# A change to a kernel

A Trainium2 kernel in raw Bass. Each change is traced through the code before it is run; then its result is given, and at the end why.

## The inputs

From the reference program:

~~~python
kernel_name = 'mk_seq_preln_d1_jaxref_r4_c6da50'
_drawn_inputs = setup_inputs
def setup_inputs(seed: int=0):
    np.random.seed(seed)
    _w = jnp.asarray
    def _L0_attn_setup():
        import jax, jax.numpy as jnp
        import numpy as np
        B, T, D = (4, 1024, 256)
        HD = 64
        H = D // HD
        C = 64
        key = jax.random.key(seed)
        k1, k2, k3 = jax.random.split(key, 3)
        out = jax.random.normal(k1, (B, T, D), jnp.float32)
        W_write = jax.random.normal(k2, (D, D), jnp.float32) * 0.03
        W_read = jax.random.normal(k3, (D, D), jnp.float32) * 0.03
        decay = jnp.full((H,), 4.6, jnp.float32)
        log_alpha = jnp.log(jnp.full((H,), 0.03, jnp.float32))
        return {'out': out, 'W_write': W_write, 'W_read': W_read, 'decay': decay, 'log_alpha': log_alpha}
    _L0_attn_in = _L0_attn_setup()
    def _L0_ffn_setup():
        import jax, jax.numpy as jnp
        import numpy as np
        NUM_EXPERTS = 8
        TOP_K = 2
        key = jax.random.key(seed)
        ks = jax.random.split(key, 6)
        B, S, D, F = (2, 512, 256, 1024)
        E = NUM_EXPERTS
        sd = 1.0 / np.sqrt(D)
        sf = 1.0 / np.sqrt(F)
        return {'x': jax.random.normal(ks[0], (B, S, D), dtype=jnp.float32), 'gate_w': jax.random.normal(ks[1], (E, D), dtype=jnp.float32) * sd, 'w1': jax.random.uniform(ks[2], (F, E, D), dtype=jnp.float32, minval=-sd, maxval=sd), 'b1': jax.random.uniform(ks[3], (E, F), dtype=jnp.float32, minval=-sd, maxval=sd), 'w2': jax.random.uniform(ks[4], (D, E, F), dtype=jnp.float32, minval=-sf, maxval=sf), 'b2': jax.random.uniform(ks[5], (E, D), dtype=jnp.float32, minval=-sf, maxval=sf)}
    _L0_ffn_in = _L0_ffn_setup()
    _d = {'L0_attn_out': _L0_attn_in['out'], 'L0_attn_W_write': _L0_attn_in['W_write'], 'L0_attn_W_read': _L0_attn_in['W_read'], 'L0_attn_decay': _L0_attn_in['decay'], 'L0_attn_log_alpha': _L0_attn_in['log_alpha'], 'L0_ffn_gate_w': _L0_ffn_in['gate_w'], 'L0_ffn_w1': _L0_ffn_in['w1'], 'L0_ffn_b1': _L0_ffn_in['b1'], 'L0_ffn_w2': _L0_ffn_in['w2'], 'L0_ffn_b2': _L0_ffn_in['b2']}
    _x0 = _d['L0_attn_out']
    _d['L0_attn_out'] = jax.random.normal(jax.random.fold_in(jax.random.key(seed), 1), (2, 2048, 256), dtype=_x0.dtype)
    del _x0
    return _d
def setup_inputs(seed=0):
    import zlib
    import numpy as np
    out = dict(_drawn_inputs(seed))
    spreads = {'L0_attn_decay': (4.599999904632568, 0.2), 'L0_attn_log_alpha': (-3.5065579414367676, 0.2)}
    factors = {'L0_ffn_b1': 8.0, 'L0_ffn_b2': 8.0}
    for name, (base, spread) in spreads.items():
        noise = np.random.default_rng([zlib.crc32(name.encode()), seed]).standard_normal(out[name].shape)
        drawn = base * np.exp(spread * noise) if base else spread * noise
        out[name] = jnp.asarray(drawn.astype(out[name].dtype))
    for name, factor in factors.items():
        out[name] = (out[name] * factor).astype(out[name].dtype)
    return out
~~~

## The kernel

This version passes the check below. Parts that the changes do not touch are left out, as marked.

~~~python
from contextlib import ExitStack
import numpy as np
import concourse.bass as bass
from concourse import mybir
F32 = mybir.dt.float32
F16 = mybir.dt.float16
BF16 = mybir.dt.bfloat16
I32 = mybir.dt.int32
U32 = mybir.dt.uint32
ALU = mybir.AluOpType
ACT = mybir.ActivationFunctionType
AX = mybir.AxisListType
P = 128
B, T, D = 2, 2048, 256
H, HD = 4, 64
E, F = 8, 1024
KD = D // P
MF = F // P
NCH = T // P
TOK = B * T
EPS = 1e-5
TILE = 256
# ... lines 23 to 29 stand in the diff
NPIECE = E * 4
EW = 4 * 2 * PIECE
HIGH_LOW = ((0, 0), (0, 1), (1, 0))
# ... lines 33 to 44 stand in the diff
def constants():
    c = np.zeros((P, NCONST), np.float32)
    p = np.arange(P)[:, None]
    f = np.arange(P)[None, :]
    def put(name, value):
        a, w = CONST[name]
        c[:, a:a + w] = value
# ... lines 52 to 58 left out
    q = np.arange(2 * NCH)[None, :]
    put("token", (q % 2) * T + (q // 2) * P + p)
    put("padtoken", TOK + 2 * p + np.arange(2)[None, :])
# ... lines 62 to 68 stand in the diff
        def sb(name, shape, dt=F32):
            return ctx.enter_context(nc.sbuf_tensor(name, shape, dt))
        def sem(name):
            return ctx.enter_context(nc.semaphore(name))
        sent = nc.dram_tensor("sent_rows", (E * CAP, ROW), F32, kind="Internal").ap()
        sent16 = sent.bitcast(F16)
        x_rows = x.rearrange("b t d -> (b t) d")
        weights = sb("weights", [P, (NPIECE + 1) * PIECE])
        halves = weights[:].bitcast(F16)
        consts = sb("consts", [P, NCONST])
        def const_of(name, rows=P):
            a, w = CONST[name]
            return consts[0:rows, a:a + w]
        ident = const_of("ident")
        before = const_of("before")
# ... lines 84 to 98 left out
        minus_half = sb("minus_half", [P, 1])
        warm = sb("warm", [P, 1])
        zcol = sb("zcol", [P, B * KD, 1])
# ... lines 102 to 115 stand in the diff
        def carve(words):
            a = at[0]
            at[0] += words
            assert at[0] <= ARENA, at[0]
            return arena[:, a:a + words]
# ... lines 121 to 138 left out
        at[0] = 0
        tile_rows = carve(2 * 4 * TILE // 2).rearrange("p (s w) -> p s w", s=2)
        tileT = carve(2 * 4 * TILE // 2).rearrange("p (s w) -> p s w", s=2)
# ... lines 142 to 150 stand in the diff
        small_at = [0]
        tiny = sb("tiny", [P, 180])
        def small(w, dt=F32):
# ... lines 154 to 177 left out
        psum = ctx.enter_context(nc.psum_tensor("psum", [P, 8, 512], F32))
# ... lines 179 to 182 left out
        ps_logit = psum[:, 1, 0:B * E].rearrange("p (b e) -> p b e", b=B)
        ps_val = psum[:, 2, :].rearrange("p (b d) -> p b d", b=2)
        ps_score = psum[:, 3:5, :].rearrange("p s (b w) -> p s b w", b=2)
# ... lines 186 to 193 stand in the diff
        gate_in = sem("gate_in")
        setup_act = sem("setup_act")
        setup_dve = sem("setup_dve")
        setup_pool = sem("setup_pool")
        x_in = [sem(f"x_in{s}") for s in range(2)]
        w_first = [sem(f"w_first{n}") for n in range(PEEL1 - 1)]
        w_in = [sem(f"w_in{s}") for s in range(2)]
        row_out = [sem(f"row_out{s}") for s in range(2)]
        x1_out = [sem(f"x1_out{s}") for s in range(2)]
        zrow_out = sem("zrow_out")
        S = {n: sem(n) for n in (
# ... lines 205 to 208 left out
            "mT_ps", "mT_done", "logit_ps", "logit_done", "top_done", "top_at_done", "shifted_done", "exp_done",
            "pick_done", "mask_done", "esum_done", "rsum_done", "masked_done", "rank_ps", "slots_done",
            "picked_done", "slot_i_done", "base_done", "gates_done", "token_done", "whi_done", "wlo_done")}
# ... lines 212 to 224 stand in the diff
        def is_int(n):
            return isinstance(n, int)
        def active(n, lag):
            return not is_int(n) or 0 <= n - lag < NCH
        def reached(eng, name, n):
            if not is_int(n) or n >= 0:
                eng.wait_ge(S[name], n + 1)
        def plainly(eng, *waits):
            for s, v in waits:
                if not is_int(v) or v > 0:
                    eng.wait_ge(s, v)
            if any(not is_int(v) for s, v in waits):
                eng.sem_inc(carrier[eng is nc.gpsimd], 1)
        def loaded(eng, slot_sem, n, par, each=16):
            if not is_int(n) or n >= 0:
                eng.wait_ge(slot_sem, (n - par) * (each // 2) + each)
# ... lines 241 to 249 left out
        def stored(eng):
            for s in range(2):
                eng.wait_ge(x1_out[s], 16 * NCH // 2)
            eng.wait_ge(zrow_out, 16)
# ... lines 254 to 264 left out
        def splits(n):
            if not is_int(n):
                return [n + 14]
            if 1 <= n < PEEL1:
                return list(range(first_load(n - 1), first_load(n)))
# ... lines 270 to 280 stand in the diff
                reached(sp, "res_done", n - 2)
                reached(sp, "xn_done", n - 2)
                sp.dma_start(xt[:, par], both(x_rows, n)).then_inc(x_in[par], 16)
            for src, dst in ((decay, gam), (log_alpha, alphas)):
                sp.dma_start(dst[:, 0:H], src.rearrange("(a h) -> a h", a=1).to_broadcast([P, H])).then_inc(decay_in, 16)
            load_x(0, 0)
            sp.dma_start(consts[:], const).then_inc(const_in, 16)
            load_x(1, 1)
            for i, src in enumerate((w_write, w_read)):
                sp.dma_start(proj_words[:, i], src.rearrange("p k d -> p (k d)")).then_inc(proj_in, 16)
            sp.dma_start(gateT[:], gate_w).then_inc(gate_in, 16)
            sp.dma_start(b1T[:], b1).then_inc(gate_in, 16)
            def load_piece(j, par):
# ... lines 294 to 296 left out
                sp.dma_start(dst, src).then_inc(w_in[par], 16)
            def step(n, par):
# ... lines 299 to 312 left out
                if is_int(n) and n in (4, 5):
# ... lines 314 to 317 left out
                    if n == 5:
                        sp.wait_ge(setup_pool, 3)
                        sp.dma_start(out[TOK:TOK + TILE, :].rearrange("(p c) d -> p (c d)", c=2),
                                     zrow).then_inc(zrow_out, 16)
                if is_int(n) and n == NCH + 1:
                    sp.wait_ge(early_done, 1)
                    sp.wait_ge(row_out[0], 64 * 6)
                    sp.wait_ge(row_out[1], 64 * 5)
# ... lines 326 to 329 left out
                if active(n, 3):
                    m = n - 3
                    reached(sp, "x1_done", m)
                    if active(n, 1):
                        reached(sp, "res_done", m + 2)
# ... lines 335 to 351 stand in the diff
            step(NCH + 2, 0)
            for name in ("val_ps", "score_ps"):
                reached(sp, name, NCH - 1)
            load_bias(0)
# ... lines 356 to 365 stand in the diff
        def _(pool):
            pool.memset(minus_half[:], -0.5).then_inc(setup_pool, 1)
            pool.memset(zcol[:], 0.0)
            pool.memset(state[:], 0.0)
            for part in range(2):
# ... lines 371 to 375 left out
            def step(n, par):
                for lag, moments, ve, rs, shift, got, mid, end, last, used, ago in (
# ... lines 378 to 381 left out
                    if active(n, lag):
# ... lines 383 to 385 left out
                        pool.tensor_scalar(shift, moments[:, :, 0], -1.0, None, ALU.mult).then_inc(S[mid], 1)
# ... lines 387 to 392 left out
                if active(n, 5):
# ... lines 394 to 399 left out
                    pool.tensor_copy(row[:, mp, :, ROW - 1].bitcast(I32), src).then_inc(S["token_done"], 1)
                    plainly(pool, *((S[name], m + 1) for name in
                                    ("token_done", "lo_done", "hi_done", "gates_done", "slot_i_done")))
                    for b in range(B):
                        for k in range(2):
                            at_bk = slot_i[:, mp, 2 * b + k:2 * b + k + 1]
                            pool.indirect_dma_start(
                                out=sent, out_offset=bass.IndirectOffsetOnAxis(ap=at_bk, axis=0),
                                in_=row[:, mp, b, :], in_offset=None).then_inc(row_out[mp], 16)
# ... lines 409 to 411 left out
            def add(i):
                if i == 0:
                    pool.wait_ge(x1_out[0], 16 * 6)
                    pool.wait_ge(x1_out[1], 16 * 5)
                if i == NE:
# ... lines 417 to 432 stand in the diff
            a.activation(gam[:], gam[:], ACT.Exp, scale=-1.0).then_inc(setup_act, 1)
            a.wait_ge(setup_dve, 2)
# ... lines 435 to 437 left out
            for h in range(H):
                a.activation(decayM[:, h % 2, h // 2, :], const_of("gap"), ACT.Exp, scale=lng[:, h:h + 1],
                             bias=alphas[:, h:h + 1])
            a.activation(decayK[:], lng[:, 0:H], ACT.Exp, scale=const_of("left")).then_inc(setup_act, 1)
            a.wait_ge(setup_dve, 6)
            for k in range(KD):
                a.activation(decayQ[:, k, :], const_of("index"), ACT.Exp, scale=lng[:, H + k:H + k + 1],
                             bias=alphas[:, H + k:H + k + 1]).then_inc(setup_act, 1)
            a.activation(decayC[:], lng[:, H:H + KD], ACT.Exp, scale=float(P)).then_inc(setup_act, 1)
            a.wait_ge(setup_act, 6)
            def split_high(j, n, par):
                if not is_int(j):
                    a.wait_ge(w_in[par], 8 * (j - 22 + par) + 16)
                    a.sem_inc(carrier_act, 1)
# ... lines 452 to 455 left out
                to, frm = j * (2 * PIECE), (j + 1) * PIECE
                to = halves[:, to:to + PIECE] if is_int(to) else halves[:, bass.ds(to, PIECE)]
# ... lines 458 to 475 left out
            def normalise(m, s):
# ... lines 477 to 479 left out
                for b in range(B):
                    last = a.activation(xm[:, s, b], res_of(m)[:, b], ACT.Identity, scale=rs2[:, b:b + 1],
                                        bias=shift2[:, b:b + 1])
                last.then_inc(S["xm_done"], 1)
            def step(n, par):
# ... lines 485 to 508 left out
                if active(n, 1):
# ... lines 510 to 512 left out
                    for h in range(H):
                        d = slice(h * HD, (h + 1) * HD)
                        last = a.activation(keys[:, 1 - par, :, d], xn[:, 1 - par, :, d], ACT.Copy,
                                            scale=decayK[:, h:h + 1])
# ... lines 517 to 527 left out
                if active(n, 0):
                    reached(a, "shift1_done", n)
                    reached(a, "xT_ps", n - 2)
                    for b in range(B):
                        last = a.activation(xn[:, par, b], xt[:, par, b], ACT.Identity, scale=rs1[par][:, b:b + 1],
                                            bias=shift1[par][:, b:b + 1])
# ... lines 534 to 536 left out
                if active(n, 2):
# ... lines 538 to 543 left out
                    a.activation(readsT[:, 0, 1 - par, :, :, 0:1].rearrange("p b k t -> p (b k) t"),
                                 ps_read[:, :, :, P - 1:P].rearrange("p b k t -> p (b k) t"),
                                 ACT.Copy).then_inc(S["read_done"], 1)
                if active(n, 3):
                    normalise(n - 3, 1 - par)
                if active(n, 0):
                    reached(a, "gain1_done", n)
                    loaded(a, x1_out[par], n - 4, par)
                    for b in range(B):
                        last = a.activation(res_of(n)[:, b], xt[:, par, b], ACT.Identity, scale=gain1[par][:, b:b + 1],
# ... lines 554 to 598 stand in the diff
            v.tensor_scalar(gam[:], gam[:], 1.0, None, ALU.add).then_inc(setup_dve, 1)
            v.wait_ge(setup_dve, 1)
            v.reciprocal(gam[:], gam[:]).then_inc(setup_dve, 1)
            for got, table in ((1, alphas), (2, lng)):
                v.wait_ge(setup_act, got)
                for side in range(2):
                    rows = slice(side * HD, (side + 1) * HD)
                    v.tensor_copy(table[rows, H:H + KD],
                                  table[rows, 0:H].rearrange("p (k s) -> p k s", s=2)[:, :, side]).then_inc(setup_dve, 1)
            v.memset(ones16[:], 1.0).then_inc(setup_dve, 1)
            v.wait_ge(const_in, 16)
            v.tensor_copy(base[:], const_of("region")).then_inc(setup_dve, 1)
            v.tensor_copy(token_i[:], const_of("token")).then_inc(setup_dve, 1)
# ... lines 612 to 614 left out
            for c in range(2):
                a0 = CONST["padtoken"][0] + c
                v.tensor_copy(pad[:, c, ROW - 1:ROW].bitcast(I32), consts[:, a0:a0 + 1]).then_inc(setup_dve, 1)
            v.wait_ge(setup_dve, 13)
            def split_low(j):
                reached(v, "whi_done", j)
                hi, lo, frm = j * (2 * PIECE), j * (2 * PIECE) + PIECE, (j + 1) * PIECE
                hi = halves[:, hi:hi + PIECE] if is_int(hi) else halves[:, bass.ds(hi, PIECE)]
                lo = halves[:, lo:lo + PIECE] if is_int(lo) else halves[:, bass.ds(lo, PIECE)]
# ... lines 624 to 650 left out
            def place(m, mp):
# ... lines 652 to 699 left out
            def step(n, par):
# ... lines 701 to 799 left out
            def link(ins):
                count[0] += 1
# ... lines 802 to 815 stand in the diff
                                     const_of("upto").rearrange("p (e j) -> p e j", e=E), ALU.mult))
                link(v.tensor_reduce(ends, c4, AX.X, ALU.add))
            def early():
# ... lines 819 to 825 stand in the diff
                spread = ends.unsqueeze(1).to_broadcast([P, NE, E])
                link(v.tensor_tensor(c5, tileno.unsqueeze(2).to_broadcast([P, NE, E]), spread, ALU.is_ge))
                v.tensor_reduce(t_exp[:, t], c5, AX.X, ALU.add)
                v.tensor_tensor(spare, ends, tiles, ALU.subtract)
                c6 = cmp2[:, 0:NE * E].rearrange("p (t e) -> p t e", t=NE)
# ... lines 831 to 835 left out
                link(v.tensor_tensor(t_off[:, t], tileno, t_begin[:, t], ALU.subtract))
                v.tensor_tensor(firsts, firsts, spare, ALU.subtract)
                link(v.scalar_tensor_tensor(out=t_start[:, t], in0=t_off[:, t], scalar=float(TILE), in1=t_base[:, t],
# ... lines 839 to 856 stand in the diff
                                       op1=ALU.add)
                link(v.scalar_tensor_tensor(out=c7, in0=c5, scalar=float(E * CAP), in1=spread(firsts), op0=ALU.mult,
                                            op1=ALU.add))
                v.tensor_reduce(t_end, c6, AX.X, ALU.min)
# ... lines 861 to 908 stand in the diff
            turn(0)
            low_rows(m, 1)
# ... lines 911 to 917 left out
            largest(m + 1)
            choose(m + 1)
# ... lines 920 to 948 stand in the diff
            three = [(k, x, w) for k in range(KD) for x, w in HIGH_LOW]
            for _ in range(8):
                pe.matmul(psum[:, 6, 0:P], ident, ident, start=True, stop=True)
# ... lines 952 to 987 left out
            def step(n, par):
# ... lines 989 to 1023 left out
                if active(n, 2):
# ... lines 1025 to 1032 left out
                    for b in range(B):
                        for k in range(KD):
                            for side in range(2):
                                h = 2 * k + side
                                pe.matmul(ps_read[side * HD:(side + 1) * HD, b, k], vals[:, b, h * HD:(h + 1) * HD],
                                          scores[:, b, side, k], start=(b == 0 and k == 0), stop=True,
                                          skip_group_check=True)
# ... lines 1040 to 1048 left out
                if active(n, 2):
                    m = n - 2
                    reached(pe, "keys_done", m)
                    for b in range(B):
                        for h in range(H):
                            d, cols = slice(h % 2 * HD, (h % 2 + 1) * HD), slice(h * HD, (h + 1) * HD)
                            last = pe.matmul(ps_state[d, b, h // 2], keys[:, par, b, cols], vals[:, b, cols],
                                             start=True, stop=True)
                    last.then_inc(S["state_ps"], 1)
# ... lines 1058 to 1065 stand in the diff
                _, got = nc.values_load_multi_w_load_instructions(
                    tile_exp_i[0:1, i:i + k], engines=(mybir.EngineType.PE,), min_val=0, max_val=E - 1,
# ... lines 1068 to 1134 stand in the diff
    from concourse.bass_utils import run_bass_kernel_spmd
    blocks = lambda w: np.ascontiguousarray(w.reshape(KD, P, -1).transpose(1, 0, 2))
    w1 = np.asarray(L0_ffn_w1).transpose(1, 2, 0)
# ... lines 1138 to 1159 left out
~~~

## The check

Each version is built for the chip and then run in the instruction-level simulator with its race detector on. The run must end, and the outputs must be finite and agree with the reference within bounds. A version can fail by a data race, a semaphore race, a deadlock, NaN or inf, wrong values, a read of memory that it has not written, or a refusal by the build. The simulator fills memory that was never written with NaN and refuses most reads of bytes that still belong to an earlier tile.

## Change 1, to the kernel above

~~~diff
--- before.py
+++ after.py
@@ -23,7 +23,10 @@
 SQ = 32
 NQ = P // SQ
 CAP = TILE + TOK
-NT = (2 * TOK + E * (TILE - 1)) // TILE
+HALF = TILE // 2
+NW = -(-(2 * TOK - E * (TILE - 1)) // TILE)
+NN = (2 * TOK - NW * TILE + E * (HALF - 1)) // HALF
+NT = NW + NN
 ROW = D + E + 1
 WSCALE = 64.0
 PIECE = 1024
@@ -33,12 +36,19 @@
 LAG = 5
 PEEL1 = LAG + 2
 NE = 4
-NF = NT - NE
+NF = NW - NE
+WIDE = [i < NE or i % 2 == 0 for i in range(NT)]
+assert NF == NN and sum(WIDE) == NW
+GROUP = [sum(4 if w else 2 for w in WIDE[:i]) for i in range(NT + 1)]
+UNIT = [sum(2 if w else 1 for w in WIDE[:i]) for i in range(NT + 1)]
+NG = GROUP[NT]
+GROUP_TILE = [i for i in range(NT) for _ in range(GROUP[i], GROUP[i + 1])]
+UNIT_TILE = [i for i in range(NT) for _ in range(UNIT[i], UNIT[i + 1])]
 CONST = {}
 _at = 0
 for _name, _width in (("ident", P), ("before", P), ("gap", P), ("index", P), ("left", 1), ("experts", E),
                       ("region", E), ("token", 2 * NCH), ("padtoken", 2), ("place", 2), ("step", TOK // TILE),
-                      ("upto", E * E), ("tile", NT)):
+                      ("half", TOK // HALF), ("upto", E * E), ("tile", NF)):
     CONST[_name] = (_at, _width)
     _at += _width
 NCONST = _at
@@ -62,7 +72,8 @@
     put("place", P * np.arange(2)[None, :] + p)
     put("step", np.arange(TOK // TILE)[None, :] * TILE)
     put("upto", (np.arange(E)[None, :] <= np.arange(E)[:, None]).reshape(1, -1))
-    put("tile", np.arange(NT)[None, :])
+    put("half", np.arange(TOK // HALF)[None, :] * HALF)
+    put("tile", np.arange(NF)[None, :])
     return c
 def build(nc, x, w_write, w_read, decay, log_alpha, gate_w, experts, b1, b2, const, out):
     with ExitStack() as ctx:
@@ -102,14 +113,14 @@
         base = sb("base", [P, E])
         token_i = sb("token_i", [P, 2 * NCH], I32)
         pad = sb("pad", [P, 2, ROW])
-        tab = sb("tab", [P, 4 * E + NT + 9 * NF])
-        cmp, cmp2, cmp3 = (sb(n, [P, NF * E]) for n in ("cmp", "cmp2", "cmp3"))
+        tab = sb("tab", [P, 4 * E + 9 * NF])
+        cmp, cmp2, cmp3 = (sb(n, [P, E * TOK // HALF]) for n in ("cmp", "cmp2", "cmp3"))
         tab_i = sb("tab_i", [P, 2 * NT], I32)
         tile_row_i = tab_i[:, 0:NT]
         tile_exp_i = tab_i[:, NT:2 * NT]
-        tile_in = sb("tile_in", [P, 4, 2, E + 1])
+        tile_in = sb("tile_in", [P, 8, E + 1])
         b1_cur = sb("b1_cur", [P, 2, MF])
-        gate_cur = sb("gate_cur", [P, 2, 2])
+        gate_cur = sb("gate_cur", [P, 4])
         ARENA = 13108
         arena = sb("arena", [P, ARENA])
         at = [0]
@@ -142,9 +153,9 @@
         b2_cur = carve(2 * D).rearrange("p (s d) -> p s d", s=2)
         turned = tileT.bitcast(F16).rearrange("p s (g h k t) -> p s h k g t", g=TILE // SQ, h=2, k=KD)
         act = carve(2 * 2 * TILE).rearrange("p (s w) -> p s w", s=2)
-        h_hi = carve(4 * TILE).bitcast(F16).rearrange("p (s m t) -> p s m t", s=4, m=2)
-        h_lo = carve(4 * TILE).bitcast(F16).rearrange("p (s m t) -> p s m t", s=4, m=2)
-        yout = carve(2 * 2 * D).rearrange("p (s c d) -> p s c d", s=2, c=2)
+        h_hi = carve(4 * TILE).bitcast(F16).rearrange("p (s w) -> p s w", s=4)
+        h_lo = carve(4 * TILE).bitcast(F16).rearrange("p (s w) -> p s w", s=4)
+        yout = carve(4 * D).rearrange("p (s d) -> p s d", s=4)
         assert at[0] <= end_early
         zrow = arena[:, end_one:end_one + 2 * D]
         assert end_one + 2 * D <= ARENA
@@ -186,8 +197,8 @@
         ps_read = psum[:, 5, :].rearrange("p (b k t) -> p b k t", b=2, k=KD)
         ps_state = psum[:, 6, 0:B * KD * HD].rearrange("p (b k i) -> p b k i", b=2, k=KD)
         ps_proj = psum[:, 7, :].rearrange("p (b d) -> p b d", b=2)
-        ps_h = psum[:, 3:5, :].rearrange("p s (m t) -> p s m t", m=2)
-        ps_y = [[psum[:, bank, 0:D] for bank in banks] for banks in ((0, 2), (5, 6))]
+        ps_h = psum[:, 3:5, :]
+        ps_y = [psum[:, bank, :].rearrange("p (l d) -> p l d", l=2) for bank in (0, 2, 5, 6)]
         const_in = sem("const_in")
         decay_in = sem("decay_in")
         proj_in = sem("proj_in")
@@ -212,13 +223,14 @@
         carrier = [sem("carrier_dve"), sem("carrier_pool")]
         carrier_act = sem("carrier_act")
         early_done = sem("early_done")
-        table_done = sem("table_done")
+        wide_done = sem("wide_done")
+        half_done = sem("half_done")
         table_step = sem("table_step")
         pad_out = sem("pad_out")
         b2_in = [sem(f"b2_in{s}") for s in range(2)]
         tile_ld = [sem(f"tile_ld{s}") for s in range(4)]
         rows_ld = [sem(f"rows_ld{s}") for s in range(2)]
-        S2 = {n: sem(n) for n in ("turned_done", "prep_done", "h_ps", "act_done", "hhi_done", "split_done", "l2_done", "ybias_done",
+        S2 = {n: sem(n) for n in ("turned_done", "prep_done", "h_ps", "act_done", "hhi_done", "split_done", "l2_done", "ylow_done", "ybias_done",
                                   "yout_done")}
         added = sem("added")
         block = ctx.enter_context(nc.Block())
@@ -270,11 +282,20 @@
             return [n + 14] if PEEL1 <= n < NCH else [30, 31] if n == NCH else []
         def has(i):
             return 0 <= i < NT
-        def came(eng, name, i, per=1, k=None):
+        def came(eng, name, i):
             if i >= 0:
-                eng.wait_ge(S2[name], i * per + (per if k is None else k + 1))
+                eng.wait_ge(S2[name], i + 1)
+        def rows_of(i):
+            return TILE if WIDE[i] else HALF
+        def groups(i):
+            return range(GROUP[i], GROUP[i + 1])
+        def units(i):
+            return range(UNIT[i], UNIT[i + 1])
+        def added_unit(eng, u):
+            if u >= 0:
+                eng.wait_ge(added, 16 * UNIT[UNIT_TILE[u] + 1])
         def in_tile(eng, i):
-            eng.wait_ge(tile_ld[i % 4], 16 * (i // 4 + 1))
+            eng.wait_ge(tile_ld[i % 4], 16 * sum(len(units(n)) for n in range(i % 4, i + 1, 4)))
         @block.sync
         def _(sp):
             def load_x(n, par):
@@ -335,17 +356,17 @@
                     sp.dma_start(both(out, m), res_of(m)).then_inc(x1_out[1 - par], 16)
             def load_rows(i):
                 came(sp, "turned_done", i - 2)
-                r = sp.value_load(tile_row_i[0:1, i:i + 1], min_val=0, max_val=E * CAP - TILE)
+                n = rows_of(i)
+                r = sp.value_load(tile_row_i[0:1, i:i + 1], min_val=0, max_val=E * CAP - n)
                 for q in range(NQ):
-                    sp.dma_start(tile_rows.bitcast(F16)[q * SQ:(q + 1) * SQ, i % 2].rearrange("j (g c) -> j g c", g=TILE // SQ),
-                                 sent16[bass.ds(r, TILE), q * P:(q + 1) * P].rearrange("(g j) c -> j g c", j=SQ)
+                    sp.dma_start(tile_rows.bitcast(F16)[q * SQ:(q + 1) * SQ, i % 2, 0:n * 4].rearrange("j (g c) -> j g c", c=P),
+                                 sent16[bass.ds(r, n), q * P:(q + 1) * P].rearrange("(g j) c -> j g c", j=SQ)
                                  ).then_inc(rows_ld[i % 2], 16)
-                if i >= 4:
-                    sp.wait_ge(added, 32 * (i - 3))
-                sp.dma_start(tile_in[:, i % 4],
-                             sent[bass.ds(r, TILE), D:ROW].rearrange("(c p) w -> p c w", c=2)).then_inc(tile_ld[i % 4], 16)
+                added_unit(sp, UNIT[i + 1] - 9)
+                for c, u in enumerate(units(i)):
+                    sp.dma_start(tile_in[:, u % 8], sent[bass.ds(r + c * P, P), D:ROW]).then_inc(tile_ld[i % 4], 16)
             def load_bias(i):
-                came(sp, "ybias_done", i - 2, 2)
+                came(sp, "ybias_done", UNIT[max(i - 1, 0)] - 1)
                 e = sp.value_load(tile_exp_i[0:1, i:i + 1], min_val=0, max_val=E - 1)
                 sp.dma_start(b2_cur[:, i % 2], b2[bass.ds(e, 1), :].to_broadcast([P, D])).then_inc(b2_in[i % 2], 16)
             stage_one(sp, step)
@@ -356,10 +377,12 @@
             load_bias(1)
             for i in range(2, NT):
                 if i == NE:
-                    sp.wait_ge(table_done, 1)
+                    sp.wait_ge(wide_done, 1)
                     for s in range(2):
                         sp.wait_ge(row_out[s], 64 * NCH // 2)
                     sp.wait_ge(pad_out, 16 * E)
+                if i == NE + 1:
+                    sp.wait_ge(half_done, 1)
                 load_rows(i)
                 load_bias(i)
         @block.gpsimd
@@ -417,16 +440,16 @@
                     stored(pool)
                 in_tile(pool, i)
                 if i > 0:
-                    pool.wait_ge(added, 32 * i)
-                for c in range(2):
-                    came(pool, "yout_done", i, 2, c)
-                    at_c = tile_in[:, i % 4, c, E:E + 1].bitcast(I32)
+                    pool.wait_ge(added, 16 * UNIT[i])
+                for u in units(i):
+                    came(pool, "yout_done", u)
+                    at_u = tile_in[:, u % 8, E:E + 1].bitcast(I32)
                     pool.indirect_dma_start(
-                        out=out, out_offset=bass.IndirectOffsetOnAxis(ap=at_c, axis=0),
-                        in_=yout[:, i % 2, c], in_offset=None, compute_op=ALU.add).then_inc(added, 16)
+                        out=out, out_offset=bass.IndirectOffsetOnAxis(ap=at_u, axis=0),
+                        in_=yout[:, u % 4], in_offset=None, compute_op=ALU.add).then_inc(added, 16)
             for i in range(NT):
                 add(i)
-            pool.wait_ge(added, 32 * NT)
+            pool.wait_ge(added, 16 * UNIT[NT])
         @block.scalar
         def _(a):
             a.wait_ge(decay_in, 32)
@@ -554,45 +577,44 @@
                                             bias=shift1[par][:, b:b + 1])
                     last.then_inc(S["res_done"], 1)
             stage_one(a, step)
-            def gelu(i, q):
-                came(a, "h_ps", i, 4, q)
-                if q == 0:
+            def gelu(g):
+                i = GROUP_TILE[g]
+                came(a, "h_ps", g)
+                if g == GROUP[i]:
                     came(a, "prep_done", i)
-                if i == 0 and q == 0:
+                if g == 0:
                     for name in ("read_ps", "state_ps"):
                         reached(a, name, NCH - 1)
-                if 4 * i + q >= 2:
-                    a.wait_ge(S2["split_done"], 4 * i + q - 1)
-                for m in range(2):
-                    mm = 2 * q + m
-                    last = a.activation(act[:, q % 2, m * TILE:(m + 1) * TILE], ps_h[:, q % 2, m], ACT.Gelu_apprx_tanh,
-                                        scale=1.0 / WSCALE, bias=b1_cur[:, i % 2, mm:mm + 1])
+                came(a, "split_done", g - 2)
+                n = rows_of(i)
+                per = 2 * TILE // n
+                for m in range(per):
+                    mm = per * (g - GROUP[i]) + m
+                    last = a.activation(act[:, g % 2, m * n:(m + 1) * n], ps_h[:, g % 2, m * n:(m + 1) * n],
+                                        ACT.Gelu_apprx_tanh, scale=1.0 / WSCALE, bias=b1_cur[:, i % 2, mm:mm + 1])
                 last.then_inc(S2["act_done"], 1)
             def scale(i):
-                for c in range(2):
-                    came(a, "ybias_done", i, 2, c)
-                    a.activation(yout[:, i % 2, c], yout[:, i % 2, c], ACT.Copy,
-                                 scale=gate_cur[:, i % 2, c:c + 1]).then_inc(S2["yout_done"], 1)
+                for u in units(i):
+                    came(a, "ybias_done", u)
+                    a.activation(yout[:, u % 4], yout[:, u % 4], ACT.Copy,
+                                 scale=gate_cur[:, u % 4:u % 4 + 1]).then_inc(S2["yout_done"], 1)
             normed_transposed(NCH - 2)
             exponential(NCH - 3)
             high_rows(NCH - 2, 0)
             exponential(NCH - 2)
-            gelu(0, 0)
+            gelu(0)
             normalise(NCH - 1, 1)
-            gelu(0, 1)
+            gelu(1)
             normed_transposed(NCH - 1)
-            gelu(0, 2)
+            gelu(2)
             exponential(NCH - 1)
             high_rows(NCH - 1, 1)
-            gelu(0, 3)
-            for i in range(1, NT + 1):
-                if has(i):
-                    gelu(i, 0)
-                    gelu(i, 1)
-                    gelu(i, 2)
-                scale(i - 1)
-                if has(i):
-                    gelu(i, 3)
+            for g in range(3, NG + 3):
+                if g < NG:
+                    gelu(g)
+                i = GROUP_TILE[g - 3]
+                if g - 3 == GROUP[i + 1] - 1:
+                    scale(i)
         @block.vector
         def _(v):
             v.wait_ge(setup_act, 1)
@@ -802,14 +824,12 @@
                 ins.then_inc(table_step, 1)
                 v.wait_ge(table_step, count[0])
             tiles, ends, firsts, spare = (tab[:, i * E:(i + 1) * E] for i in range(4))
-            t_shift = tab[:, 4 * E:4 * E + NT]
-            t_exp, t_begin, t_off, t_end, t_first, t_own, t_base, t_start = (
-                tab[:, 4 * E + NT + i * NF:4 * E + NT + (i + 1) * NF] for i in range(8))
-            J = TOK // TILE
-            def count_tiles(rows):
-                c3 = cmp[:, 0:E * J].rearrange("p (e j) -> p e j", e=E)
-                link(v.tensor_tensor(c3, rows.unsqueeze(2).to_broadcast([P, E, J]),
-                                     const_of("step").unsqueeze(1).to_broadcast([P, E, J]), ALU.is_gt))
+            t_shift, t_exp, t_begin, t_off, t_end, t_first, t_own, t_base, t_start = (
+                tab[:, 4 * E + i * NF:4 * E + (i + 1) * NF] for i in range(9))
+            def count_tiles(rows, steps, n):
+                c3 = cmp[:, 0:E * n].rearrange("p (e j) -> p e j", e=E)
+                link(v.tensor_tensor(c3, rows.unsqueeze(2).to_broadcast([P, E, n]),
+                                     const_of(steps).unsqueeze(1).to_broadcast([P, E, n]), ALU.is_gt))
                 link(v.tensor_reduce(tiles, c3, AX.X, ALU.add))
                 c4 = cmp[:, 0:E * E].rearrange("p (e j) -> p e j", e=E)
                 link(v.tensor_tensor(c4, tiles.unsqueeze(1).to_broadcast([P, E, E]),
@@ -819,7 +839,7 @@
                 reached(v, "base_done", NCH - LAG - 1)
                 link(v.scalar_tensor_tensor(out=spare, in0=base[:], scalar=float(1 - TILE), in1=const_of("region"),
                                             op0=ALU.add, op1=ALU.subtract))
-                count_tiles(spare)
+                count_tiles(spare, "step", TOK // TILE)
                 t = slice(0, NE)
                 tileno = const_of("tile")[:, t]
                 c5 = cmp[:, 0:NE * E].rearrange("p (t e) -> p t e", t=NE)
@@ -839,18 +859,42 @@
                                             op0=ALU.mult, op1=ALU.add))
                 v.scalar_tensor_tensor(out=firsts, in0=firsts, scalar=float(TILE), in1=const_of("region"),
                                        op0=ALU.mult, op1=ALU.add)
-                v.memset(t_shift[:, t], 0.0)
                 v.tensor_copy(tile_exp_i[:, t], t_exp[:, t])
                 link(v.tensor_copy(tile_row_i[:, t], t_start[:, t]))
                 v.sem_inc(early_done, 1)
-            def table():
-                t = slice(NE, NT)
-                tileno = const_of("tile")[:, 0:NF]
-                spread = lambda x: x.unsqueeze(1).to_broadcast([P, NF, E])
+            spread = lambda x: x.unsqueeze(1).to_broadcast([P, NF, E])
+            c5, c6, c7 = (c[:, 0:NF * E].rearrange("p (t e) -> p t e", e=E) for c in (cmp, cmp2, cmp3))
+            def count_wide():
                 reached(v, "base_done", NCH - 1)
                 link(v.tensor_tensor(spare, base[:], firsts, ALU.subtract))
-                count_tiles(spare)
-                c5, c6, c7 = (c[:, 0:NF * E].rearrange("p (t e) -> p t e", e=E) for c in (cmp, cmp2, cmp3))
+                link(v.tensor_scalar(spare, spare, float(1 - TILE), None, ALU.add))
+                count_tiles(spare, "step", TOK // TILE)
+            def table_wide():
+                tileno = const_of("tile")
+                link(v.tensor_tensor(c5, tileno.unsqueeze(2).to_broadcast([P, NF, E]), spread(ends), ALU.is_ge))
+                v.tensor_reduce(t_exp, c5, AX.X, ALU.add)
+                v.tensor_tensor(spare, ends, tiles, ALU.subtract)
+                v.scalar_tensor_tensor(out=c7, in0=c5, scalar=float(E * CAP), in1=spread(firsts), op0=ALU.mult,
+                                       op1=ALU.add)
+                link(v.tensor_tensor(c6, c5, spread(ends), ALU.mult))
+                v.tensor_reduce(t_first, c7, AX.X, ALU.min)
+                v.tensor_scalar(spare, spare, float(NF), None, ALU.min)
+                v.tensor_copy(tile_exp_i[:, NE::2], t_exp)
+                link(v.tensor_reduce(t_begin, c6, AX.X, ALU.max))
+                link(v.tensor_tensor(t_off, tileno, t_begin, ALU.subtract))
+                v.tensor_scalar(tiles, ends, float(NF), None, ALU.min)
+                link(v.scalar_tensor_tensor(out=t_start, in0=t_off, scalar=float(TILE), in1=t_first, op0=ALU.mult,
+                                            op1=ALU.add))
+                v.tensor_tensor(tiles, tiles, spare, ALU.subtract)
+                link(v.tensor_copy(tile_row_i[:, NE::2], t_start))
+                v.sem_inc(wide_done, 1)
+            def count_half():
+                link(v.scalar_tensor_tensor(out=firsts, in0=tiles, scalar=float(TILE), in1=firsts, op0=ALU.mult,
+                                            op1=ALU.add))
+                link(v.tensor_tensor(spare, base[:], firsts, ALU.subtract))
+                count_tiles(spare, "half", TOK // HALF)
+            def table_half():
+                tileno = const_of("tile")
                 link(v.tensor_tensor(c5, tileno.unsqueeze(2).to_broadcast([P, NF, E]), spread(ends), ALU.is_ge))
                 v.tensor_reduce(t_exp, c5, AX.X, ALU.add)
                 v.scalar_tensor_tensor(out=c6, in0=c5, scalar=float(E * CAP), in1=spread(base[:]), op0=ALU.mult,
@@ -861,48 +905,60 @@
                 v.tensor_reduce(t_first, c7, AX.X, ALU.min)
                 link(v.tensor_tensor(c5, c5, spread(ends), ALU.mult))
                 link(v.tensor_reduce(t_begin, c5, AX.X, ALU.max))
+            def place_half():
+                tileno = const_of("tile")
                 v.tensor_scalar(t_own, t_exp, float(E), None, ALU.is_lt)
-                v.tensor_scalar(t_base, t_first, float(TILE), None, ALU.add)
+                v.tensor_scalar(t_base, t_first, float(HALF), None, ALU.add)
                 link(v.tensor_tensor(t_off, tileno, t_begin, ALU.subtract))
-                link(v.scalar_tensor_tensor(out=t_base, in0=t_off, scalar=float(TILE), in1=t_base, op0=ALU.mult,
+                link(v.scalar_tensor_tensor(out=t_base, in0=t_off, scalar=float(HALF), in1=t_base, op0=ALU.mult,
                                             op1=ALU.add))
                 link(v.tensor_tensor(t_start, t_base, t_end, ALU.min))
-                v.tensor_tensor(t_shift[:, t], t_base, t_start, ALU.subtract)
-                link(v.scalar_tensor_tensor(out=t_start, in0=t_start, scalar=float(-TILE), in1=t_own, op0=ALU.add,
+                v.tensor_tensor(t_shift, t_base, t_start, ALU.subtract)
+                link(v.scalar_tensor_tensor(out=t_start, in0=t_start, scalar=float(-HALF), in1=t_own, op0=ALU.add,
                                             op1=ALU.mult))
-                v.tensor_copy(tile_row_i[:, t], t_start)
+                v.tensor_copy(tile_row_i[:, NE + 1::2], t_start)
                 link(v.tensor_scalar(t_exp, t_exp, float(E - 1), None, ALU.min))
-                link(v.tensor_copy(tile_exp_i[:, t], t_exp))
-                v.sem_inc(table_done, 1)
+                link(v.tensor_copy(tile_exp_i[:, NE + 1::2], t_exp))
+                v.sem_inc(half_done, 1)
             def prepare(i):
                 e = v.value_load(tile_exp_i[0:1, i:i + 1], min_val=0, max_val=E - 1)
-                came(v, "act_done", i - 2, 4)
+                came(v, "act_done", GROUP[max(i - 1, 0)] - 1)
                 v.tensor_copy(b1_cur[:, i % 2], b1T[:].rearrange("p e m -> p (e m)")[:, bass.ds(e * MF, MF)])
                 in_tile(v, i)
-                came(v, "yout_done", i - 2, 2)
-                v.scalar_tensor_tensor(out=gate_cur[:, i % 2], in0=const_of("place"), scalar=t_shift[:, i:i + 1],
-                                       in1=tile_in[:, i % 4, :, bass.ds(e, 1)].rearrange("p c w -> p (c w)"),
-                                       op0=ALU.is_ge, op1=ALU.mult).then_inc(S2["prep_done"], 1)
+                came(v, "yout_done", UNIT[max(i - 1, 0)] - 1)
+                for u in units(i):
+                    own = tile_in[:, u % 8, bass.ds(e, 1)]
+                    if WIDE[i]:
+                        last = v.tensor_copy(gate_cur[:, u % 4:u % 4 + 1], own)
+                    else:
+                        n = (i - NE) // 2
+                        last = v.scalar_tensor_tensor(out=gate_cur[:, u % 4:u % 4 + 1], in0=const_of("place")[:, 0:1],
+                                                      scalar=t_shift[:, n:n + 1], in1=own, op0=ALU.is_ge, op1=ALU.mult)
+                last.then_inc(S2["prep_done"], 1)
             def turn(i):
                 v.wait_ge(rows_ld[i % 2], 16 * NQ * (i // 2 + 1))
-                came(v, "h_ps", i - 2, 4)
-                v.transpose(tileT[:, i % 2].bitcast(F16), tile_rows[:, i % 2].bitcast(F16)).then_inc(S2["turned_done"], 1)
-            def split(i, q):
-                came(v, "act_done", i, 4, q)
-                came(v, "l2_done", i - 1, 4, q)
-                hi = h_hi[:, q].rearrange("p m t -> p (m t)")
-                v.tensor_copy(hi, act[:, q % 2]).then_inc(S2["hhi_done"], 1)
-                came(v, "hhi_done", i, 4, q)
-                v.tensor_tensor(h_lo[:, q].rearrange("p m t -> p (m t)"), act[:, q % 2], hi,
+                came(v, "h_ps", GROUP[max(i - 1, 0)] - 1)
+                w = slice(0, 2 * rows_of(i))
+                v.transpose(tileT[:, i % 2, w].bitcast(F16), tile_rows[:, i % 2, w].bitcast(F16)).then_inc(S2["turned_done"], 1)
+            def split(g):
+                came(v, "act_done", g)
+                came(v, "l2_done", g - 4)
+                v.tensor_copy(h_hi[:, g % 4], act[:, g % 2]).then_inc(S2["hhi_done"], 1)
+                came(v, "hhi_done", g)
+                v.tensor_tensor(h_lo[:, g % 4], act[:, g % 2], h_hi[:, g % 4],
                                 ALU.subtract).then_inc(S2["split_done"], 1)
             def finish(i):
-                came(v, "l2_done", i, 4)
+                came(v, "l2_done", GROUP[i + 1] - 1)
                 v.wait_ge(b2_in[i % 2], 16 * (i // 2 + 1))
-                if i >= 2:
-                    v.wait_ge(added, 32 * (i - 1))
-                for c in range(2):
-                    v.scalar_tensor_tensor(out=yout[:, i % 2, c], in0=ps_y[i % 2][c], scalar=1.0 / WSCALE,
+                added_unit(v, UNIT[i + 1] - 5)
+                for u in units(i):
+                    v.scalar_tensor_tensor(out=yout[:, u % 4], in0=ps_y[u % 4][:, 1], scalar=1.0 / WSCALE,
                                            in1=b2_cur[:, i % 2], op0=ALU.mult,
+                                           op1=ALU.add).then_inc(S2["ylow_done"], 1)
+                for u in units(i):
+                    came(v, "ylow_done", u)
+                    v.scalar_tensor_tensor(out=yout[:, u % 4], in0=ps_y[u % 4][:, 0], scalar=1.0 / WSCALE,
+                                           in1=yout[:, u % 4], op0=ALU.mult,
                                            op1=ALU.add).then_inc(S2["ybias_done"], 1)
             stage_one(v, step)
             m = NCH - 3
@@ -920,29 +976,36 @@
             prepare(0)
             low_rows(m + 1, 0)
             place(m + 1, 0)
-            split(0, 0)
+            split(0)
             logits(m + 2)
             largest(m + 2)
             choose(m + 2)
-            split(0, 1)
+            split(1)
+            turn(1)
             low_rows(m + 2, 1)
             place(m + 2, 1)
-            turn(1)
             prepare(1)
-            split(0, 2)
-            split(0, 3)
-            table()
-            for i in range(1, NT + 1):
-                if has(i):
-                    split(i, 0)
-                finish(i - 1)
-                if has(i):
-                    split(i, 1)
-                    if has(i + 1):
+            split(2)
+            for g in range(3, NG + 3):
+                i = GROUP_TILE[g - 3]
+                if g - 3 == GROUP[i + 1] - 1:
+                    finish(i)
+                if g < NG:
+                    split(g)
+                    i = GROUP_TILE[g]
+                    if i > 0 and i + 1 < NT and g == GROUP[i] + (1 if WIDE[i] else 0):
                         turn(i + 1)
                         prepare(i + 1)
-                    split(i, 2)
-                    split(i, 3)
+                if g == 3:
+                    count_wide()
+                if g == 4:
+                    table_wide()
+                if g == 6:
+                    count_half()
+                if g == 7:
+                    table_half()
+                if g == 8:
+                    place_half()
         @block.tensor
         def _(pe):
             pe.wait_ge(const_in, 16)
@@ -1058,8 +1121,9 @@
             stage_one(pe, step)
             def w1_of(e, k, lo, m):
                 return halves[:, bass.ds(e * EW + ((2 * k + lo) * PIECE + m * P), P)]
-            def w2_of(e, m, lo):
-                return halves[:, bass.ds(e * EW + ((2 * (2 + m // 4) + lo) * PIECE + m % 4 * D), D)]
+            def w2_of(e, m):
+                both_halves = halves[:, bass.ds(e * EW + (2 * (2 + m // 4) * PIECE + m % 4 * D), 2 * PIECE)]
+                return both_halves.rearrange("p (l c) -> p l c", l=2)[:, :, 0:D]
             e_of = {}
             def load_experts(i):
                 k = min(NE, NT - i)
@@ -1068,67 +1132,67 @@
                     skip_runtime_bounds_check_because="the table holds a minimum with the last expert")
                 for n, e in enumerate(got):
                     e_of[i + n] = e
-            def first(i, q):
-                if q == 0:
-                    if i == 0:
+            def pair(f, z):
+                if f is not None:
+                    i = GROUP_TILE[f]
+                    n = rows_of(i)
+                    per = 2 * TILE // n
+                    if f == 0:
                         pe.wait_ge(early_done, 1)
                         reached(pe, "wlo_done", NPIECE - 1)
                         load_experts(0)
-                    came(pe, "turned_done", i)
-                if 4 * i + q >= 2:
-                    pe.wait_ge(S2["act_done"], 4 * i + q - 1)
-                for mm in range(2):
-                    n = 0
-                    for k in range(KD):
-                        for lo, part in ((0, 0), (0, 1), (1, 0)):
-                            last = pe.matmul(ps_h[:, q % 2, mm], w1_of(e_of[i], k, lo, 2 * q + mm),
-                                             turned[:, i % 2, part, k],
-                                             start=(n == 0), stop=(n == 3 * KD - 1))
-                            n += 1
-                last.then_inc(S2["h_ps"], 1)
-            def second(i, q):
-                came(pe, "split_done", i, 4, q)
-                if q == 0:
-                    came(pe, "ybias_done", i - 2, 2)
-                for mm in range(2):
-                    m = 2 * q + mm
-                    for c in range(2):
-                        hh = h_hi[:, q, mm, c * P:(c + 1) * P]
-                        hl = h_lo[:, q, mm, c * P:(c + 1) * P]
-                        for n, (lhs, lo) in enumerate(((hh, 0), (hl, 0), (hh, 1))):
-                            last = pe.matmul(ps_y[i % 2][c], lhs, w2_of(e_of[i], m, lo), start=(m == 0 and n == 0),
-                                             stop=(m == MF - 1 and n == 2))
-                last.then_inc(S2["l2_done"], 1)
-            first(0, 0)
+                    if f == GROUP[i]:
+                        came(pe, "turned_done", i)
+                    came(pe, "act_done", f - 2)
+                if z is not None:
+                    t = GROUP_TILE[z]
+                    per_z = 1 if WIDE[t] else 2
+                    cols = rows_of(t)
+                for r in range(4):
+                    if f is not None:
+                        for mm, k in [(r // 2, r % 2)] if WIDE[i] else [(r, 0), (r, 1)]:
+                            for at, (lo, part) in enumerate(((0, 0), (0, 1), (1, 0))):
+                                last = pe.matmul(ps_h[:, f % 2, mm * n:(mm + 1) * n],
+                                                 w1_of(e_of[i], k, lo, per * (f - GROUP[i]) + mm),
+                                                 turned[:, i % 2, part, k, 0:n // SQ],
+                                                 start=(k == 0 and at == 0), stop=(k == KD - 1 and at == 2))
+                        if r == 3:
+                            last.then_inc(S2["h_ps"], 1)
+                    if z is not None:
+                        if r == 0:
+                            came(pe, "split_done", z)
+                            if z == GROUP[t]:
+                                came(pe, "ybias_done", UNIT[t + 1] - 5)
+                        mm, c = (r // 2, r % 2) if WIDE[t] else (r, 0)
+                        m = mm + (z - GROUP[t]) * (2 * TILE // cols)
+                        to = ps_y[UNIT[t] % 4 if c == 0 else (UNIT[t] + 1) % 4]
+                        at = slice(mm * cols + c * P, mm * cols + (c + 1) * P)
+                        pe.matmul(to, h_hi[:, z % 4, at], w2_of(e_of[t], m), start=(m == 0), stop=(m == MF - 1),
+                                  skip_group_check=True)
+                        last = pe.matmul(to[:, 0], h_lo[:, z % 4, at], w2_of(e_of[t], m)[:, 0], start=False,
+                                         stop=(m == MF - 1), skip_group_check=True)
+                        if r == 3:
+                            last.then_inc(S2["l2_done"], 1)
+            pair(0, None)
             turn_normed(NCH - 2, 0)
             project(NCH - 1, 1)
             score_experts(NCH - 2)
             rank(NCH - 3)
-            first(0, 1)
+            pair(1, None)
             rank(NCH - 2)
-            first(0, 2)
+            pair(2, None)
             turn_normed(NCH - 1, 1)
-            second(0, 0)
+            pair(3, 0)
             score_experts(NCH - 1)
-            first(0, 3)
-            second(0, 1)
+            pair(4, 1)
             rank(NCH - 1)
-            for i in range(1, NT + 1):
-                if has(i):
-                    first(i, 0)
-                second(i - 1, 2)
-                if has(i):
-                    first(i, 1)
-                second(i - 1, 3)
-                if has(i):
-                    first(i, 2)
-                    second(i, 0)
-                    first(i, 3)
-                    if has(i + 1) and (i + 1) % NE == 0:
-                        if i + 1 == NE:
-                            pe.wait_ge(table_done, 1)
-                        load_experts(i + 1)
-                    second(i, 1)
+            for g in range(5, NG + 3):
+                i = GROUP_TILE[min(g, NG - 1)]
+                if g < NG and (i + 1) % NE == 0 and i + 1 < NT and g == GROUP[i + 1] - 1:
+                    if i + 1 == NE:
+                        pe.wait_ge(half_done, 1)
+                    load_experts(i + 1)
+                pair(g if g < NG else None, g - 3)
 def kernel(L0_attn_out, L0_attn_W_write, L0_attn_W_read, L0_attn_decay, L0_attn_log_alpha,
            L0_ffn_gate_w, L0_ffn_w1, L0_ffn_b1, L0_ffn_w2, L0_ffn_b2):
     import concourse.bacc as bacc
~~~

### Trace

1. Hunks in order.
- Constants: `HALF`, `NW`, `NN`, `NT`, `WIDE`, `GROUP`, `UNIT`, and the tables `half` and `tile`.
- Buffers: `tab`, `cmp*`, `tile_in` (8 unit slots), `gate_cur` (4), `h_hi`/`h_lo` (4 group slots), `yout` (4 units), `ps_y` (whole banks 0, 2, 5, 6).
- Semaphores: `table_done` becomes `wide_done` and `half_done`; `ylow_done` is new; `came` now takes a plain index.
- SP: `load_rows` and `load_bias` use per-tile sizes and unit counts.
- Pool: one scatter-add per unit.
- ACT: `gelu(g)`, with `scale(i)` driven by a flat loop over g.
- DVE: the table is cut into wide and half parts; `prepare`, `turn`, `split` and `finish` are re-indexed, and their calls move into a flat loop.
- PE: `pair(f, z)` interleaves layer one of group f with layer two of group z; `w2_of` spans high and low halves.

2. Constants. 2·TOK = 8192. `NW` = ceil((8192 − 2040)/256) = 25. `NN` = (8192 − 6400 + 1016)//128 = 21. `NT` = 46 and `NF` = 25 − 4 = 21 = `NN`. Wide tiles are 0..3 and 4, 6, ..., 44, which makes 25. `GROUP` starts 0, 4, 8, 12, 16, 20, 22, and `NG` = 142. `UNIT` starts 0, 2, 4, 6, 8, 10, 11, and ends at 71. The asserts hold.

3. Are there always 25 full wide tiles? The floors of the expert counts sum to at least (8192 − 8·255)/256, rounded up to 25. Four are taken early, so at least 21 remain. The 1792 rows left need at most 21 half tiles. The slices `NE::2` and `NE+1::2` of 46 columns hold 21 each. `count_tiles` with "half" needs 8·32 = 256 columns, which is the new width of `cmp`. The views c5..c7 need 168. This closes.

4. Table hazards. In `table_wide`, `spare` is first written before `link(v.tensor_tensor(c6, ...))` and rewritten after it. `tiles` is rewritten before the `link` on `t_start` and used after that link. `tiles` then holds min(ends, 21) − min(ends − tiles, 21), the wide tiles each expert really gets, and `count_half` advances `firsts` by it. The arithmetic closes.

5. `tile_in` slots. Loading the last unit of tile i overwrites unit `UNIT[i+1]-9`, and `added_unit(sp, UNIT[i + 1] - 9)` waits for the add of that unit's tile. Pool waits for `16 * UNIT[i]` before tile i's adds, so only one tile's adds are in flight and the threshold is unambiguous.
   Can `tile_ld[i % 4]` mix tiles i and i+4? The load of i+4 waits for `turned_done` of i+2. DVE reaches that only after `prepare(i)` has passed `in_tile(v, i)`. The full count of tile i has then arrived, so the mix is excluded.

6. Operand sizes. `w2_of` for e=7, m=7 starts at 57344 + 6144 + 768 = 64256 and ends at 66304, inside 33·1024·2 = 67584 half-words. The output `to` is 2×256 = 512 fp32, one PSUM bank. The Trainium skill's PSUM page allows one bank per matmul and says that `first_mm` clears the bank's bits; `start=(m == 0)` is on the first matmul of that bank, and the `h_lo` matmul with `start=False` adds to columns just written. The view of bank 0 in stage one is left out, so its upper half cannot be checked.

7. DVE order around the first tiles, before the loop: `prepare(0)`, `split(0)`, `split(1)`, `turn(1)`, `prepare(1)`, `split(2)`. `prepare(1)` waits on `UNIT[0]-1` = −1, so it waits for nothing. Then `for g in range(3, NG + 3)`:
   - g=3: g−3 = 0, `GROUP_TILE[0]` = 0, 0 ≠ 3, no finish; `split(3)`; tile 0 is excluded by `i > 0`; `count_wide()`.
   - g=4: g−3 = 1, no finish; `split(4)`; i=1, and 4 ≠ GROUP[1]+1 = 5; `table_wide()`.
   - g=5: g−3 = 2 ≠ 3, no finish; `split(5)`; i=1 and 5 == 5, so `turn(2)` and `prepare(2)` run.
   - g=6: g−3 = 3 == GROUP[1]−1, so `finish(0)` would run here.

8. Do the waits of `turn(2)` and `prepare(2)` hold at g=5? `turn(2)` waits for `came(v, "h_ps", GROUP[1] - 1)`, h_ps ≥ 4, which PE gives in `pair(3, 0)`. `prepare(2)` waits for act_done ≥ 4, from `gelu(3)`, which needs only h_ps 4 and split_done 2. Its `in_tile` needs tile 2's load, which SP issues after turned_done of tile 0, with an empty `added_unit(-3)` (`UNIT[3] - 9`). These close.
   Next comes `came(v, "yout_done", UNIT[max(i - 1, 0)] - 1)` with i=2: UNIT[1] − 1 = 1, so it waits for yout_done ≥ 2, both units of tile 0.

9. Who raises yout_done? Only ACT's `scale(i)`, after `came(a, "ybias_done", u)`. ybias_done is raised only in `finish(i)`, and `finish(0)` stands on DVE at g=6, after the `prepare(2)` of g=5. DVE therefore waits for a value that depends on its own later instruction. ACT runs `gelu(3)`, `gelu(4)`, `gelu(5)`; at g=6, `gelu(6)` needs split_done 5, available, and an h_ps that PE may or may not reach. Whichever it is, `scale(0)` can never pass ybias_done ≥ 1.

10. Could the removed order have met the same wait? The old loop ran `split(i, 0)`, `finish(i - 1)`, `split(i, 1)`, then `prepare(i + 1)`, and that wait too covered tile i−1 for `prepare(i + 1)`. `finish(i-1)` stood first. The new loop puts it at g = GROUP[i]+2, while `prepare(i+1)` is at GROUP[i]+1 for a wide tile and at GROUP[i] for a half one. The inversion holds for every tile, and no data or timing affects it.

11. Does anything else in the loop help? With 4 slots in `gate_cur`, tile 2's units 4 and 5 do reuse slots 0 and 1 of tile 0, so the wait guards a real reuse; it is simply placed ahead of its producer. The Trainium skill's PSUM page calls VectorE's queue strict FIFO, so `finish(0)` cannot overtake.

12. Remaining places. `finish` waits for ylow_done before re-reading `yout`, and PE's ybias_done wait at `UNIT[t+1]-5` matches the four banks. These are consistent. No certain race or illegal operand appears before g=5. The fault met first, on every schedule, is DVE at `prepare(2)` waiting for yout_done ≥ 2 while `finish(0)` is queued behind it. ACT, PE, Pool and SP then stall on it in turn. The forecast is a deadlock.

Verdict before the run: it deadlocks (chance of passing: 3 in 100).

### Result

The version deadlocked.

~~~text
DeadlockException: Deadlock detected!
simulate(): machine quiescent with 7 timeline(s) still parked — deadlock:
  Core 0: DVE waits for ACT, ACT waits for DVE.
  The program has branches, so an instruction said to be still to come may never run.
  Core 0: DVE is stuck at I-25169 (FusedRegOps, just before kernel.py:932): yout_done (Sem202) is 0 and must be >= 2. ACT I-4373 (Activation, kernel.py:599) would add 1, but ACT is stuck at it; 70 more instructions would add to it.
  Core 0: ACT is stuck at I-4373 (Activation, kernel.py:599): ybias_done (Sem201) is 0 and must be >= 1. DVE I-6295 (TensorScalarPtr, kernel.py:960) would add 1, but comes 7 instructions after I-25169, where DVE is stuck; 70 more instructions would add to it.
  Core 0: PL is stuck at I-3312 (RegisterMove, just before kernel.py:447): yout_done (Sem202) is 0 and must be >= 1. ACT I-4373 (Activation, kernel.py:599) would add 1, but ACT is stuck at it; 70 more instructions would add to it.
  Core 0: SP is stuck at I-408 (TensorLoad, kernel.py:370): ybias_done (Sem201) is 0 and must be >= 2. DVE I-6295 (TensorScalarPtr, kernel.py:960) would add 1, but comes 7 instructions after I-25169, where DVE is stuck; 70 more instructions would add to it.
  Core 0: PE is stuck at I-25407 (FusedRegOps, just before kernel.py:1155): act_done (Sem196) is 7 and must be >= 8. ACT I-4379 (Activation, kernel.py:593) would add 1, but comes 4 instructions after I-4373, where ACT is stuck; 134 more instructions would add to it.
~~~

## Trying a fix

Step 9 found it: DVE's `yout_done` at 0, needed 2, is `prepare(2)`; ACT's `ybias_done` at 0 is `scale(0)`. Moving `prepare` later would meet `gelu(GROUP[i + 1])`, ahead of `scale(i - 1)` after half tiles. Eight `gate_cur` slots instead let its wait name unit `UNIT[i + 1] - 9`.

~~~diff
--- before.py
+++ after.py
@@ -121,5 +121,5 @@
         tile_in = sb("tile_in", [P, 8, E + 1])
         b1_cur = sb("b1_cur", [P, 2, MF])
-        gate_cur = sb("gate_cur", [P, 4])
+        gate_cur = sb("gate_cur", [P, 8])
         ARENA = 13108
         arena = sb("arena", [P, ARENA])
@@ -598,5 +598,5 @@
                     came(a, "ybias_done", u)
                     a.activation(yout[:, u % 4], yout[:, u % 4], ACT.Copy,
-                                 scale=gate_cur[:, u % 4:u % 4 + 1]).then_inc(S2["yout_done"], 1)
+                                 scale=gate_cur[:, u % 8:u % 8 + 1]).then_inc(S2["yout_done"], 1)
             normed_transposed(NCH - 2)
             exponential(NCH - 3)
@@ -926,12 +926,12 @@
                 v.tensor_copy(b1_cur[:, i % 2], b1T[:].rearrange("p e m -> p (e m)")[:, bass.ds(e * MF, MF)])
                 in_tile(v, i)
-                came(v, "yout_done", UNIT[max(i - 1, 0)] - 1)
+                came(v, "yout_done", UNIT[i + 1] - 9)
                 for u in units(i):
                     own = tile_in[:, u % 8, bass.ds(e, 1)]
                     if WIDE[i]:
-                        last = v.tensor_copy(gate_cur[:, u % 4:u % 4 + 1], own)
+                        last = v.tensor_copy(gate_cur[:, u % 8:u % 8 + 1], own)
                     else:
                         n = (i - NE) // 2
-                        last = v.scalar_tensor_tensor(out=gate_cur[:, u % 4:u % 4 + 1], in0=const_of("place")[:, 0:1],
+                        last = v.scalar_tensor_tensor(out=gate_cur[:, u % 8:u % 8 + 1], in0=const_of("place")[:, 0:1],
                                                       scalar=t_shift[:, n:n + 1], in1=own, op0=ALU.is_ge, op1=ALU.mult)
                 last.then_inc(S2["prep_done"], 1)
~~~

`prepare(2)` no longer waits for `yout_done`. For later tiles, the unit eight back belongs to a tile at least three earlier, whose `finish` and `scale` precede on both engines, and the wait still covers the slot being overwritten. The cost is four fp32 words per partition, with the SBUF total not fully printed. Half tiles and the upper half of PSUM bank 0 have not been proved by the run, so a hidden second fault is the main risk. Chance of passing: 80 in 100.

The patched version passed the check.

The run confirms the five edited lines in the simulator; the patched version was not run on a chip. It cures the fault: `prepare` stays ahead of `finish`, and each `gate_cur` slot is still held until the unit that last used it is scaled. Nothing of the change is given up and no wait is added; the cost is four more words per partition. The half tiles and `ps_y` passed with it. The check found no other fault.

## Why change 1 failed

The deciding rule is that an engine cannot wait on a value that needs its own later instruction: the code's waits, with VectorE and ScalarE strict FIFO by the PSUM page of the Trainium skill. Before the change, `finish(i - 1)` stood ahead of `prepare(i + 1)` in DVE's loop, so the same wait was met. A chip would hang too.

The trace in hindsight. The forecast of the trace was right, and steps 7 to 9 decided it. The counts agree with the message: 71 units match one increment plus 70 more. Step 10 overreaches in "The inversion holds for every tile": `prepare(0)` and `prepare(1)` wait for no `yout_done`, as step 7 says of the latter, so it holds for `prepare(2)` to `prepare(45)`. Step 9 left open whether PE would feed `gelu(6)`; act_done 7 shows that it ran. Step 6 left the stage-one view of bank 0 unchecked because its lines are left out; the patched version passes with the same `ps_y`, which covers the simulator only.

To carry over. When straight-line calls per tile become a flat loop with a lag, compute for each wait the loop trip at which it runs and the trip at which the same engine issues the instruction that its producer needs, and check that the latter comes first.
